# A change to a kernel

A Trainium2 kernel in Tile for eight cores. Each change is traced through the code before it is run; then its result is given, and at the end why.

## The inputs

From the reference program:

~~~python
kernel_name = 'mk_seq_preln_d1_jaxref_r4_4589a2'
~~~

The reference program's inputs, by name, type and shape, before any split over the cores:

~~~text
L0_attn_hidden_states: bfloat16 [4, 512, 512]
L0_attn_Wq: bfloat16 [512, 1024]
L0_attn_Wk: bfloat16 [512, 1024]
L0_attn_Wv: bfloat16 [512, 2048]
L0_attn_Wg: bfloat16 [512, 2048]
L0_attn_Ws: bfloat16 [512, 1024]
L0_attn_Wo: bfloat16 [2048, 512]
L0_attn_g_norm_weight: bfloat16 [128]
L0_ffn_gate_w: bfloat16 [512, 1536]
L0_ffn_up_w: bfloat16 [512, 1536]
L0_ffn_down_w: bfloat16 [1536, 512]
L0_ffn_gate_scale: bfloat16 [1536]
L0_ffn_up_scale: bfloat16 [1536]
L0_ffn_down_scale: bfloat16 [512]
~~~

## The kernel

This version passes the check below.

~~~python
import concourse.bass as bass
import concourse.tile as tile
from concourse import mybir
from concourse.libnrt import logical_to_physical_core_id, get_dma_mask_from_physical
from concourse.masks import make_identity
F32 = mybir.dt.float32
BF16 = mybir.dt.bfloat16
I16 = mybir.dt.int16
ACTF = mybir.ActivationFunctionType
ALU = mybir.AluOpType
AX = mybir.AxisListType
ALL8 = ("core_a", "core_b", "hbm")
P = 128
T = 512
D = 512
NC = 4
NP = 4
EPS = 1e-5
def input_shard_spec():
    return {
        "L0_attn_hidden_states": (("core_a", "core_b"), None, None),
        "L0_attn_Wq": (None, "hbm"),
        "L0_attn_Wk": (None, "hbm"),
        "L0_attn_Wv": (None, "hbm"),
        "L0_attn_Wg": (None, "hbm"),
        "L0_attn_Ws": (None, "hbm"),
        "L0_attn_Wo": ("hbm", None),
        "L0_ffn_gate_w": ("hbm", ("core_a", "core_b")),
        "L0_ffn_up_w": ("hbm", ("core_a", "core_b")),
        "L0_ffn_down_w": (None, ALL8),
        "L0_ffn_gate_scale": (("core_a", "core_b"),),
        "L0_ffn_up_scale": (("core_a", "core_b"),),
        "L0_ffn_down_scale": (ALL8,),
    }
def chip_peer(arm, rank):
    logical = arm.logical - arm.logical % 8 + rank
    node = int(arm) // 128 * 128
    phys = None
    for k in range(8):
        cand = type(arm)(int(arm) - int(arm) % 8 + k, n=arm_n(arm))
        if cand.logical == logical:
            phys = cand
    assert phys is not None and phys.pa.rid == arm.pa.rid
    mask = get_dma_mask_from_physical((int(arm) - node), (int(phys) - node))
    return phys.pa.pnc, phys.pa.rid, mask
def arm_n(arm):
    return 128
def kernel(tc: tile.TileContext, ins: dict, outs: list) -> None:
    nc = tc.nc
    out = outs[0]
    x_d = ins["L0_attn_hidden_states"]
    groups = [list(range(8))]
    pid = nc.vector.partition_id()
    PE = mybir.EngineType.PE
    with (
        tc.sbuf_pool(name="const", bufs=1) as cp,
        tc.sbuf_pool(name="wk", bufs=2) as wk,
        tc.psum_pool(name="ps", bufs=6) as ps,
        tc.psum_pool(name="pst", bufs=1) as pst,
    ):
        nc.scalar.preload_act_table_set("silu_and_others")
        xb = cp.tile([P, NC, D], BF16, name="xb")
        wg = cp.tile([P, 4, 1024], BF16, name="wg")
        wq = cp.tile([P, 4, 512], BF16, name="wq")
        wkk = cp.tile([P, 4, 512], BF16, name="wkk")
        ws = cp.tile([P, 4, 512], BF16, name="ws")
        wv = cp.tile([P, 4, 1024], BF16, name="wv")
        wo = cp.tile([P, 8, 512], BF16, name="wo")
        gn = cp.tile([P, 1], BF16, name="gn")
        FW = 2304
        fw = cp.tile([P, FW], BF16, name="fw")
        fs = cp.tile([P, 832], BF16, name="fs")
        for c in range(NC):
            nc.sync.dma_start(out=xb[:, c, :], in_=x_d[0, c * P:(c + 1) * P, :])
        nc.sync.dma_start(out=wkk[:], in_=ins["L0_attn_Wk"][:].rearrange("(k p) n -> p k n", p=P))
        nc.sync.dma_start(out=wq[:], in_=ins["L0_attn_Wq"][:].rearrange("(k p) n -> p k n", p=P))
        wg_v = ins["L0_attn_Wg"][:].rearrange("(k p) n -> p k n", p=P)
        for n in range(2):
            nc.sync.dma_start(out=wg[:, :, n * 512:(n + 1) * 512], in_=wg_v[:, :, n * 512:(n + 1) * 512])
        nc.sync.dma_start(out=ws[:], in_=ins["L0_attn_Ws"][:].rearrange("(k p) n -> p k n", p=P))
        nc.sync.dma_start(out=fw[:, 0:768].rearrange("p (k n) -> p k n", k=2),
                          in_=ins["L0_ffn_gate_w"][:].rearrange("(k p) n -> p k n", p=P))
        nc.sync.dma_start(out=fw[:, 768:1536].rearrange("p (k n) -> p k n", k=2),
                          in_=ins["L0_ffn_up_w"][:].rearrange("(k p) n -> p k n", p=P))
        nc.sync.dma_start(out=fw[:, 1536:2304].rearrange("p (t d) -> p t d", t=12),
                          in_=ins["L0_ffn_down_w"][:].rearrange("(t p) d -> p t d", p=P))
        nc.sync.dma_start(out=fs[:, 0:384], in_=ins["L0_ffn_gate_scale"][:].unsqueeze(0).to_broadcast([P, 384]))
        nc.sync.dma_start(out=fs[:, 384:768], in_=ins["L0_ffn_up_scale"][:].unsqueeze(0).to_broadcast([P, 384]))
        nc.sync.dma_start(out=fs[:, 768:832], in_=ins["L0_ffn_down_scale"][:].unsqueeze(0).to_broadcast([P, 64]))
        nc.sync.dma_start(out=wv[:], in_=ins["L0_attn_Wv"][:].rearrange("(k p) n -> p k n", p=P))
        nc.sync.dma_start(out=gn[:], in_=ins["L0_attn_g_norm_weight"][:].rearrange("(p o) -> p o", o=1))
        nc.sync.dma_start(out=wo[:], in_=ins["L0_attn_Wo"][:].rearrange("(h p) n -> p h n", p=P))
        ident = cp.tile([P, P], BF16, name="ident")
        make_identity(nc, ident[:])
        mhalf = cp.tile([P, 8], F32, name="mhalf")
        nc.gpsimd.memset(mhalf[:], -0.5)
        oneb = cp.tile([P, 1], F32, name="oneb")
        nc.gpsimd.memset(oneb[:], 1.0)
        epsb = cp.tile([P, 1], F32, name="epsb")
        nc.gpsimd.memset(epsb[:], EPS)
        ones = cp.tile([P, P], BF16, name="ones")
        nc.gpsimd.memset(ones[:], 1.0)
        mask = cp.tile([P, P], BF16, name="mask")
        nc.gpsimd.affine_select(out=mask[:], in_=ones[:], pattern=[[1, P]],
                                compare_op=ALU.is_ge, fill=0.0, base=0, channel_multiplier=-1)
        def psum(name, dt=F32):
            return ps.tile([P, 512 if dt == F32 else 1024], dt, name=name, tag="pp")
        def layernorm(src, dst, n=P):
            st = wk.tile([P, 6], F32, name="ln_st")
            mv = wk.tile([P, 2], F32, name="ln_mv")
            rs = wk.tile([P, 1], F32, name="ln_rs")
            nc.vector.bn_stats(out=st[0:n], in_=src)
            nc.vector.bn_aggr(out=mv[0:n], in_=st[0:n])
            nc.gpsimd.tensor_scalar(out=rs[0:n], in0=mv[0:n, 1:2], scalar1=EPS, scalar2=None, op0=ALU.add)
            nc.gpsimd.tensor_tensor(out=rs[0:n], in0=rs[0:n], in1=mhalf[0:n, 0:1], op=ALU.pow)
            nc.vector.tensor_scalar(out=dst, in0=src, scalar1=mv[0:n, 0:1], scalar2=rs[0:n],
                                    op0=ALU.subtract, op1=ALU.mult)
        warm = psum("warm")
        for _ in range(8):
            nc.tensor.matmul(warm[:, 0:128], lhsT=ones[:], rhs=ones[:], start=True, stop=True)
            nc.tensor.matmul(warm[:, 0:512].rearrange("p (a b) -> p a b", a=4), lhsT=ones[:],
                             rhs=ones[:].unsqueeze(1).to_broadcast([P, 4, P]), start=True, stop=True)
        xnT = cp.tile([P, 4, T], BF16, name="xnT")
        for c in range(NC):
            xn = wk.tile([P, D], BF16, name="xn")
            layernorm(xb[:, c, :], xn[:])
            pt = psum("pt", BF16)
            for k in range(4):
                nc.tensor.transpose(pt[:, k * P:(k + 1) * P], xn[:, k * P:(k + 1) * P], ident[:])
            nc.scalar.activation(out=xnT[:, :, c * P:(c + 1) * P],
                                 in_=pt[:, 0:512].rearrange("p (k t) -> p k t", k=4), func=ACTF.Copy)
        qT = cp.tile([P, NP, T], BF16, name="qT")
        kT = cp.tile([P, NP, T], BF16, name="kT")
        psH = pst.tile([P, 512], F32, name="psH")
        psH2 = pst.tile([P, 512], F32, name="psH2")
        eacc = cp.tile([P, 512], BF16, name="eacc")
        part = cp.tile([P, NC, 512], BF16, name="part")
        recv0 = cp.tile([P, 512], BF16, name="recv0")
        recvh = [cp.tile([64, 2, 512], BF16, name=f"recvh{i}") for i in range(2)]
        osend = [cp.tile([P, 512 if g == 0 else 256], BF16, name=f"osend{g}") for g in range(3)]
        gath = [cp.tile([P, 8, 512 if g == 0 else 256], BF16, name=f"gath{g}") for g in range(3)]
        every = cp.tile([P, 8, FW], BF16, name="every")
        gnf = cp.tile([P, 1], F32, name="gnf")
        nc.vector.tensor_copy(out=gnf[:], in_=gn[:])
        st_prev = [None, None]
        sgT = cp.tile([P, 8, T], BF16, name="sgT")
        mb = mask[:].unsqueeze(1).to_broadcast([P, NP, P])
        CH = [dict() for _ in range(NC)]
        def g_heads(h0, h1):
            for h in range(h0, h1):
                pg = psum("pg")
                for k in range(4):
                    nc.tensor.matmul(pg[:], lhsT=wg[:, k, h * P:(h + 1) * P], rhs=xnT[:, k, :],
                                     start=k == 0, stop=k == 3)
                nc.scalar.activation(out=sgT[:, h, :], in_=pg[:], func=ACTF.Silu)
        def sl(c):
            return slice(c * P, (c + 1) * P)
        def st_s(c):
            pe = psum("pe")
            for k in range(4):
                nc.tensor.matmul(pe[:], lhsT=xnT[:, k, sl(c)], rhs=ws[:, k, :], start=k == 0, stop=k == 3)
            E = wk.tile([P, 512], BF16, name="E")
            es = wk.tile([P, 512], F32, name="es", bufs=1)
            nc.vector.tensor_scalar(out=es[:], in0=pe[:], scalar1=-32.0, scalar2=32.0, op0=ALU.max, op1=ALU.min)
            nc.scalar.activation(out=E[:], in_=es[:], func=ACTF.Exp)
            CH[c]["E"] = E
        def st_qk(c):
            tk = sl(c)
            for w, dst, isq in ((wkk, kT, False), (wq, qT, True)):
                pq = psum("pq")
                for p in range(NP):
                    for k in range(4):
                        nc.tensor.matmul(pq[:, p * P:(p + 1) * P], lhsT=w[:, k, p * P:(p + 1) * P], rhs=xnT[:, k, tk],
                                         start=k == 0, stop=k == 3)
                pv3 = pq[:].rearrange("p (a t) -> p a t", a=NP)
                if isq and c:
                    nc.scalar.activation(out=dst[:, :, tk], in_=pv3, func=ACTF.Copy, scale=0.125)
                elif isq:
                    nc.vector.tensor_scalar(out=dst[:, :, tk], in0=pv3, scalar1=0.125, scalar2=None, op0=ALU.mult)
                elif c:
                    nc.scalar.activation(out=dst[:, :, tk], in_=pv3, func=ACTF.Copy)
                else:
                    nc.vector.tensor_copy(out=dst[:, :, tk], in_=pv3)
        def st_s1(c):
            tk = sl(c)
            s1 = [psum("s1a"), psum("s1b")]
            with tc.manual_schedule(engines={PE}):
                for p in range(NP):
                    for e in range(2):
                        r = slice(e * 64, (e + 1) * 64)
                        nc.tensor.matmul(s1[e][:, p * P:(p + 1) * P], lhsT=kT[r, p, tk], rhs=qT[r, p, tk],
                                         start=True, stop=True)
            A1 = [wk.tile([P, NP, P], BF16, name=f"A1{e}") for e in range(2)]
            for e in range(2):
                nc.scalar.activation(out=A1[e][:], in_=s1[e][:].rearrange("p (a t) -> p a t", a=NP), func=ACTF.Copy)
                nc.gpsimd.affine_select(out=A1[e][:], in_=A1[e][:], pattern=[[0, NP], [1, P]],
                                        compare_op=ALU.is_ge, fill=0.0, base=0, channel_multiplier=-1)
            CH[c]["A1"] = A1
        def st_z(c):
            E = CH[c]["E"]
            pz_ = psum("pz")
            nc.tensor.matmul(pz_[:], lhsT=mask[:], rhs=E[:], start=True, stop=c == 0)
            if c:
                nc.tensor.matmul(pz_[:], lhsT=ones[:], rhs=eacc[:], start=False, stop=True)
            rz = wk.tile([P, 512], F32, name="rz")
            nc.scalar.activation(out=rz[:], in_=pz_[:], func=ACTF.Ln)
            nc.scalar.activation(out=rz[:], in_=rz[:], func=ACTF.Exp, scale=-1.0)
            if c == 0:
                nc.gpsimd.tensor_copy(out=eacc[:], in_=E[:])
            elif c < 3:
                nc.gpsimd.tensor_tensor(out=eacc[:], in0=eacc[:], in1=E[:], op=ALU.add)
            CH[c]["rz"] = rz
        def st_et(c):
            E = CH[c]["E"]
            pet = psum("pet", BF16)
            for p in range(NP):
                nc.tensor.transpose(pet[:, p * P:(p + 1) * P], E[:, p * P:(p + 1) * P], ident[:])
            ET = wk.tile([P, NP, P], BF16, name="ET")
            nc.vector.tensor_copy(out=ET[:], in_=pet[:, 0:512].rearrange("p (a t) -> p a t", a=NP))
            CH[c]["ET"] = ET
        def st_v(c):
            V = wk.tile([P, 1024], BF16, name="V")
            for n in range(2):
                pv = psum("pv")
                for k in range(4):
                    nc.tensor.matmul(pv[:], lhsT=xnT[:, k, sl(c)], rhs=wv[:, k, n * 512:(n + 1) * 512],
                                     start=k == 0, stop=k == 3)
                nc.scalar.activation(out=V[:, n * 512:(n + 1) * 512], in_=pv[:], func=ACTF.Copy)
            CH[c]["V"] = V
        def st_h(c):
            if c == 3:
                return
            E = CH[c]["E"]
            pk = psum("pk", BF16)
            for p in range(NP):
                nc.tensor.transpose(pk[:, p * P:(p + 1) * P], kT[:, p, sl(c)], ident[:])
            kt_ = wk.tile([P, 512], BF16, name="kt_")
            nc.vector.tensor_copy(out=kt_[:], in_=pk[:, 0:512])
            with tc.manual_schedule(engines={PE}):
                for h in range(8):
                    p, e = h // 2, h % 2
                    r = slice(e * 64, (e + 1) * 64)
                    nc.tensor.matmul(psH[r, p * 64:(p + 1) * 64], lhsT=kt_[:, h * 64:(h + 1) * 64],
                                     rhs=E[:, h * 64:(h + 1) * 64], start=c == 0 and p == 0, stop=c == 2,
                                     skip_group_check=True)
            hs = wk.tile([P, 256], BF16, name="hs")
            nc.scalar.activation(out=hs[:], in_=psH[:, 0:256], func=ACTF.Copy)
            CH[c]["hs"] = hs
        def st_h2(c):
            if c == 3:
                return
            E, V = CH[c]["E"], CH[c]["V"]
            with tc.manual_schedule(engines={PE}):
                for h in range(8):
                    p, e = h // 2, h % 2
                    r = slice(e * 64, (e + 1) * 64)
                    nc.tensor.matmul(psH2[r, p * P:(p + 1) * P], lhsT=E[:, h * 64:(h + 1) * 64],
                                     rhs=V[:, h * P:(h + 1) * P], start=c == 0 and p == 0, stop=c == 2,
                                     skip_group_check=True)
            h2s = wk.tile([P, 512], BF16, name="h2s")
            nc.scalar.activation(out=h2s[:], in_=psH2[:], func=ACTF.Copy)
            CH[c]["h2s"] = h2s
        def st_ok(c):
            tk = sl(c)
            E, A1, rz = CH[c]["E"], CH[c]["A1"], CH[c]["rz"]
            pok = [psum("pok0"), psum("pok1")]
            with tc.manual_schedule(engines={PE}):
                if c:
                    hs = CH[c - 1]["hs"]
                    for p in range(NP):
                        for e in range(2):
                            r = slice(e * 64, (e + 1) * 64)
                            nc.tensor.matmul(pok[e][:, p * 64:(p + 1) * 64], lhsT=qT[r, p, tk],
                                             rhs=hs[r, p * 64:(p + 1) * 64], start=p == 0, stop=False,
                                             skip_group_check=True)
                for p in range(NP):
                    for e in range(2):
                        o = p * P + e * 64
                        CH[c]["ok_mm"] = nc.tensor.matmul(pok[e][:, p * 64:(p + 1) * 64], lhsT=A1[e][:, p, :],
                                                          rhs=E[:, o:o + 64], start=c == 0 and p == 0, stop=True,
                                                          skip_group_check=True).ins
            okn = wk.tile([P, 512], F32, name="okn")
            for e in range(2):
                nc.vector.tensor_tensor(out=okn[:].rearrange("t (p e m) -> t p e m", e=2, m=64)[:, :, e, :],
                                        in0=pok[e][:, 0:256].rearrange("t (p m) -> t p m", m=64),
                                        in1=rz[:].rearrange("t (p e m) -> t p e m", e=2, m=64)[:, :, e, :], op=ALU.mult)
            mx = wk.tile([P, 8], F32, name="mx")
            ok3 = okn[:].rearrange("p (h m) -> p h m", h=8)
            nc.vector.tensor_reduce(out=mx[:], in_=ok3, axis=AX.X, op=ALU.max)
            nc.vector.tensor_tensor(out=ok3, in0=ok3, in1=mx[:].unsqueeze(2).to_broadcast([P, 8, 64]),
                                    op=ALU.subtract)
            ee = wk.tile([P, 512], F32, name="ee")
            nc.scalar.activation(out=ee[:], in_=okn[:], func=ACTF.Exp)
            L = wk.tile([P, 8], F32, name="L")
            nc.vector.tensor_reduce(out=L[:], in_=ee[:].rearrange("p (h m) -> p h m", h=8), axis=AX.X, op=ALU.add)
            nc.vector.reciprocal(out=L[:], in_=L[:])
            PZ = wk.tile([P, 512], BF16, name="PZ")
            nc.gpsimd.tensor_tensor(out=okn[:], in0=ee[:], in1=rz[:], op=ALU.mult)
            nc.vector.tensor_tensor(out=PZ[:].rearrange("p (h m) -> p h m", h=8), in0=ok3,
                                    in1=L[:].unsqueeze(2).to_broadcast([P, 8, 64]), op=ALU.mult)
            CH[c]["PZ"] = PZ
        def st_pzt(c):
            PZ = CH[c]["PZ"]
            ppt = psum("ppt", BF16)
            for p in range(NP):
                nc.tensor.transpose(ppt[:, p * P:(p + 1) * P], PZ[:, p * P:(p + 1) * P], ident[:])
            PZT = wk.tile([P, NP, P], BF16, name="PZT")
            nc.vector.tensor_copy(out=PZT[:], in_=ppt[:, 0:512].rearrange("p (a t) -> p a t", a=NP))
            CH[c]["PZT"] = PZT
        def st_s2(c):
            ET, PZT = CH[c]["ET"], CH[c]["PZT"]
            s2 = [psum("s2a"), psum("s2b")]
            with tc.manual_schedule(engines={PE}):
                for p in range(NP):
                    for e in range(2):
                        r = slice(e * 64, (e + 1) * 64)
                        nc.tensor.matmul(s2[e][:, p * P:(p + 1) * P], lhsT=ET[r, p, :], rhs=PZT[r, p, :],
                                         start=True, stop=True)
            A2 = [wk.tile([P, NP, P], BF16, name=f"A2{e}") for e in range(2)]
            for e in range(2):
                nc.vector.tensor_tensor(out=A2[e][:], in0=s2[e][:].rearrange("p (a t) -> p a t", a=NP),
                                        in1=mb, op=ALU.mult)
            CH[c]["A2"] = A2
        def st_ov(c):
            tk = sl(c)
            V, A2, PZT = CH[c]["V"], CH[c]["A2"], CH[c]["PZT"]
            pov = [psum("pov0"), psum("pov1")]
            with tc.manual_schedule(engines={PE}):
                if c:
                    h2s = CH[c - 1]["h2s"]
                    for p in range(NP):
                        for e in range(2):
                            r = slice(e * 64, (e + 1) * 64)
                            nc.tensor.matmul(pov[e][:, p * P:(p + 1) * P], lhsT=h2s[r, p * P:(p + 1) * P],
                                             rhs=PZT[r, p, :], start=p == 0, stop=False, skip_group_check=True)
                for e in range(2):
                    for p in range(NP):
                        h = 2 * p + e
                        nc.tensor.matmul(pov[e][:, p * P:(p + 1) * P], lhsT=V[:, h * P:(h + 1) * P], rhs=A2[e][:, p, :],
                                         start=c == 0 and p == 0, stop=True, skip_group_check=True)
            og = [wk.tile([P, 512], BF16, name=f"og{e}") for e in range(2)]
            sqs = []
            for e in range(2):
                sq = wk.tile([P, 512], BF16, name="sq")
                sqs.append(sq)
                nc.scalar.activation(out=sq[:], in_=pov[e][:], func=ACTF.Square)
                nc.vector.scalar_tensor_tensor(
                    out=og[e][:].rearrange("v (p t) -> v p t", p=NP), in0=pov[e][:].rearrange("v (p t) -> v p t", p=NP),
                    scalar=gnf[:], in1=sgT[:].rearrange("v (p e) t -> v p e t", e=2)[:, :, e, tk],
                    op0=ALU.mult, op1=ALU.mult)
            CH[c]["og"], CH[c]["sq"] = og, sqs
        def st_rms(c):
            og = CH[c]["og"]
            for e in range(2):
                pss = psum("pss")
                nc.tensor.matmul(pss[:], lhsT=ones[:], rhs=CH[c]["sq"][e][:], start=True, stop=True)
                rl = wk.tile([P, 512], F32, name="rl")
                nc.scalar.activation(out=rl[:], in_=pss[:], func=ACTF.Ln, scale=1.0 / 128, bias=epsb[:])
                rr = wk.tile([P, 512], BF16, name="rr")
                nc.scalar.activation(out=rr[:], in_=rl[:], func=ACTF.Exp, scale=-0.5)
                nc.vector.tensor_tensor(out=og[e][:], in0=og[e][:], in1=rr[:], op=ALU.mult)
        def st_wo(c):
            og = CH[c]["og"]
            py = psum("py")
            with tc.manual_schedule(engines={PE}):
                for e in range(2):
                    for p in range(NP):
                        nc.tensor.matmul(py[:], lhsT=og[e][:, p * P:(p + 1) * P], rhs=wo[:, 2 * p + e, :],
                                         start=e == 0 and p == 0, stop=e == 1 and p == 3)
            nc.vector.scalar_tensor_tensor(out=part[:, c, :], in0=xb[:, c, :], scalar=0.5, in1=py[:],
                                           op0=ALU.mult, op1=ALU.add)
        def ffn_weights():
            ex = cp.tile([P, FW], BF16, name="ex")
            for j in range(3):
                s = slice(j * 768, (j + 1) * 768)
                nc.vector.tensor_scalar(out=ex[:, s].bitcast(I16), in0=fw[:, s].bitcast(I16), scalar1=0x7F80,
                                        scalar2=None, op0=ALU.bitwise_and)
                nc.vector.tensor_scalar(out=ex[:, s], in0=ex[:, s], scalar1=2.0 ** -6, scalar2=24.0,
                                        op0=ALU.max, op1=ALU.mult)
                nc.vector.tensor_tensor(out=fw[:, s], in0=fw[:, s], in1=ex[:, s], op=ALU.add)
                nc.vector.tensor_tensor(out=fw[:, s], in0=fw[:, s], in1=ex[:, s], op=ALU.subtract)
                rep, n, so = (2, 384, j * 384) if j < 2 else (12, 64, 768)
                nc.vector.tensor_tensor(
                    out=fw[:, s].rearrange("p (r n) -> p r n", r=rep),
                    in0=fw[:, s].rearrange("p (r n) -> p r n", r=rep),
                    in1=fs[:, so:so + n].unsqueeze(1).to_broadcast([P, rep, n]), op=ALU.mult)
            with tc.collective(replica_groups=groups, shared_outs=[every[:]], sems=1, alternate_barrier_sems=True) as cc:
                inc = cc.remote_dma_broadcast_einops(every[:], fw[:], remote_sem=cc.sems[0], repeat="R p f -> S p R f")
                cc.wait_inc(cc.sems[0], inc, acquire=[every[:]])
        def engines(arm, src, dst):
            base = int(arm) - int(arm) % 8
            a = [type(arm)(base + k, n=128) for k in range(8) if type(arm)(base + k, n=128).logical % 8 == src][0]
            return bin(chip_peer(a, dst)[2]).count("1")
        def exchange0():
            with tc.collective(replica_groups=groups, shared_outs=[recv0[:]], sems=1, alternate_barrier_sems=True) as cc:
                for arm in tc.SwitchCoreId([mybir.EngineType.Pool], n=128):
                    rank = arm.logical % 8
                    pnc, rid, m = chip_peer(arm, rank ^ 1)
                    cc.remote_dma(recv0[:], part[:, 1 - rank % 2, :], remote_sem=cc.sems[0],
                                  pid=pnc, routing_id=rid, dma_engine_mask=m)
                    n_eng = engines(arm, rank ^ 1, rank)
                cc.wait_inc(cc.sems[0], n_eng, acquire=[recv0[:]], expected_ns=1500)
        def exchange_half(c):
            rv = recvh[c - 2]
            with tc.collective(replica_groups=groups, shared_outs=[rv[:]], sems=1, alternate_barrier_sems=True) as cc:
                for arm in tc.SwitchCoreId([mybir.EngineType.Pool], n=128):
                    rank = arm.logical % 8
                    for d in (rank ^ 1, rank):
                        pnc, rid, m = chip_peer(arm, d)
                        cc.remote_dma(rv[:, int(d == rank), :], part[(d % 2) * 64:(d % 2) * 64 + 64, c, :],
                                      remote_sem=cc.sems[0], pid=pnc, routing_id=rid, dma_engine_mask=m)
                    n_eng = engines(arm, rank ^ 1, rank) + engines(arm, rank, rank)
                cc.wait_inc(cc.sems[0], n_eng, acquire=[rv[:]], expected_ns=1500)
        FF = [dict(), dict(), dict()]
        NT = (128, 64, 64)
        def ffn_in(g):
            n = NT[g]
            x1 = cp.tile([P, 512], F32, name=f"x1{g}")
            if g == 0:
                nc.vector.tensor_tensor(out=x1[:], in0=part[:, bass.ds(pid % 2, 1), :].rearrange("p o f -> p (o f)"),
                                        in1=recv0[:], op=ALU.add)
            else:
                nc.vector.tensor_tensor(out=x1[0:n, :], in0=recvh[g - 1][:, 0, :], in1=recvh[g - 1][:, 1, :], op=ALU.add)
            xn2 = wk.tile([P, 512], BF16, name="xn2")
            layernorm(x1[0:n, :], xn2[0:n, :], n)
            pt = psum("pt2", BF16)
            for k in range(4):
                nc.tensor.transpose(pt[:, k * n:(k + 1) * n], xn2[0:n, k * P:(k + 1) * P], ident[0:n, 0:n])
            x2T = wk.tile([P, 4, n], BF16, name=f"x2T{n}")
            nc.scalar.activation(out=x2T[:], in_=pt[:, 0:4 * n].rearrange("p (k t) -> p k t", k=4), func=ACTF.Copy)
            if g:
                nc.sync.dma_start(out=x1[64:128, 0:256], in_=x1[0:64, 256:512])
            hT = cp.tile([P, 12 * n], BF16, name=f"hT{g}")
            FF[g].update(x1=x1, x2T=x2T, hT=hT)
        def gu_mm(g, gu, q):
            n = NT[g]
            pgu = psum("pgu")
            per = 512 // n
            for i in range(min(per, 12 - q * per)):
                ct = q * per + i
                rp, j = ct // 3, ct % 3
                for k in range(4):
                    o = gu * 768 + (k % 2) * 384 + j * 128
                    nc.tensor.matmul(pgu[:, i * n:(i + 1) * n], lhsT=every[:, 2 * rp + k // 2, o:o + P],
                                     rhs=FF[g]["x2T"][:, k, :], start=k == 0, stop=k == 3)
            return pgu
        def cols(g, q):
            return slice(q * 512, min((q + 1) * 512, 12 * NT[g]))
        gs_all = wg[:].rearrange("p k n -> p (k n)")[:, 0:1536]
        def ffn_gate0(q):
            pg = gu_mm(0, 0, q)
            b = slice((q % 2) * 1024, (q % 2 + 1) * 1024)
            gc = wkk[:].rearrange("p k n -> p (k n)")[:, b].bitcast(F32)
            ge = wq[:].rearrange("p k n -> p (k n)")[:, b].bitcast(F32)
            nc.vector.tensor_scalar(out=gc, in0=pg[:], scalar1=-80.0, scalar2=None, op0=ALU.max)
            nc.scalar.activation(out=ge, in_=gc, func=ACTF.Exp, scale=-1.0)
            nc.scalar.activation(out=ge, in_=ge, func=ACTF.Ln, bias=oneb[:])
            nc.scalar.activation(out=ge, in_=ge, func=ACTF.Exp, scale=-1.0)
            nc.gpsimd.tensor_tensor(out=gs_all[:, cols(0, q)], in0=gc, in1=ge, op=ALU.mult)
        def ffn_up0(q):
            pu = gu_mm(0, 1, q)
            nc.vector.tensor_tensor(out=FF[0]["hT"][:, cols(0, q)], in0=pu[:], in1=gs_all[:, cols(0, q)], op=ALU.mult)
        def ffn_gu(g, q):
            cs = cols(g, q)
            w = cs.stop - cs.start
            pg = gu_mm(g, 0, q)
            slu = wk.tile([P, 512], BF16, name="slu")
            nc.scalar.activation(out=slu[:, 0:w], in_=pg[:, 0:w], func=ACTF.Silu)
            pu = gu_mm(g, 1, q)
            nc.vector.tensor_tensor(out=FF[g]["hT"][:, cs], in0=pu[:, 0:w], in1=slu[:, 0:w], op=ALU.mult)
        def ffn_down(g):
            n, hT, x1 = NT[g], FF[g]["hT"], FF[g]["x1"]
            py = psum("pyf")
            if g == 0:
                for ct in range(12):
                    nc.tensor.matmul(py[:], lhsT=hT[:, ct * n:(ct + 1) * n],
                                     rhs=every[:, :, 1536 + ct * 64:1536 + (ct + 1) * 64], start=ct == 0, stop=ct == 11)
                nc.vector.tensor_tensor(out=osend[g][:], in0=py[:], in1=x1[:], op=ALU.add)
            else:
                with tc.manual_schedule(engines={PE}):
                    for ct in range(12):
                        for hf in range(2):
                            nc.tensor.matmul(py[hf * 64:(hf + 1) * 64, 0:256], lhsT=hT[:, ct * n:(ct + 1) * n],
                                             rhs=every[:, 4 * hf:4 * hf + 4, 1536 + ct * 64:1536 + (ct + 1) * 64],
                                             start=ct == 0, stop=ct == 11, skip_group_check=True)
                nc.vector.tensor_tensor(out=osend[g][:], in0=py[:, 0:256], in1=x1[:, 0:256], op=ALU.add)
        def gather(g):
            gs, outs_ = (g,), [gath[g][:]]
            with tc.collective(replica_groups=groups, shared_outs=outs_, sems=1, alternate_barrier_sems=True) as cc:
                for arm in tc.SwitchCoreId([mybir.EngineType.Pool], n=128):
                    rank = arm.logical % 8
                    pnc, rid, m = chip_peer(arm, 0)
                    for g in gs:
                        cc.remote_dma(gath[g][:, rank, :], osend[g][:], remote_sem=cc.sems[0],
                                      pid=pnc, routing_id=rid, dma_engine_mask=m)
                    if rank == 0:
                        tot = len(gs) * sum(engines(arm, r, 0) for r in range(8))
                        cc.wait_inc(cc.sems[0], tot, acquire=outs_, expected_ns=3300 if g == 0 else 2000)
            for g in gs:
                for r in range(2):
                    gr = gath[g][:].rearrange("p (b r) f -> p b r f", r=2)[:, :, r, :]
                    if g == 0:
                        nc.sync.dma_start(out=out[:, r * P:(r + 1) * P, :].rearrange("b p f -> p b f"), in_=gr)
                    else:
                        t0 = (g + 1) * P + r * 64
                        for hf in range(2):
                            (nc.scalar if hf and g == 2 else nc.sync).dma_start(
                                out=out[:, t0:t0 + 64, hf * 256:(hf + 1) * 256].rearrange("b t f -> t b f"),
                                in_=gr[hf * 64:(hf + 1) * 64])
        for g in range(3):
            for r in range(8):
                tc.keep_in_program_order(nc.gpsimd.memset(gath[g][:, r, :], 0.0))
        st_qk(0)
        g_heads(0, 8)
        st_s1(0)
        ffn_weights()
        pre = tc.keep_in_program_order(nc.scalar.preload_act_table_set("natural_log_exp_and_others"))
        with tc.issue_after(pre.ins):
            st_s(0), st_v(0), st_z(0), st_et(0), st_h(0)
            st_ok(0), st_s(1), st_qk(1), st_s1(1), st_v(1)
            st_pzt(0), st_z(1), st_et(1), st_s2(0), st_h2(0), st_s(2), st_ov(0)
            st_ok(1), st_rms(0), st_qk(2), st_s1(2), st_wo(0)
            st_pzt(1), st_h(1), st_z(2), st_et(2), st_s2(1), st_h2(1), st_v(2), st_ov(1)
            st_ok(2), st_rms(1), st_s(3), st_qk(3), st_s1(3), st_wo(1)
            exchange0()
            st_pzt(2), st_h(2), st_z(3), st_et(3), st_s2(2), st_h2(2), st_v(3), st_ov(2)
            st_ok(3)
            st_rms(2)
            with tc.issue_after(CH[3]["ok_mm"]):
                ffn_in(0)
            ffn_gate0(0), st_wo(2)
            exchange_half(2)
            ffn_gate0(1)
            st_pzt(3)
            ffn_gate0(2)
            st_s2(3)
            ffn_up0(0), ffn_up0(1)
            st_ov(3)
            ffn_up0(2)
            st_rms(3)
            ffn_down(0)
            st_wo(3)
            exchange_half(3)
            pre2 = tc.keep_in_program_order(nc.scalar.preload_act_table_set("silu_and_others"))
            with tc.issue_after(pre2.ins):
                ffn_in(1)
                for q in range(2):
                    ffn_gu(1, q)
                ffn_in(2)
                gather(0)
                ffn_down(1)
                gather(1)
                for q in range(2):
                    ffn_gu(2, q)
                ffn_down(2)
                gather(2)
~~~

## The check

Each version is built for the chip and then run in the instruction-level simulator with its race detector on. The run must end, and the outputs must be finite and agree with the reference within bounds. A version can fail by a data race, a semaphore race, a deadlock, NaN or inf, wrong values, a read of memory that it has not written, or a refusal by the build. The simulator fills memory that was never written with NaN and refuses most reads of bytes that still belong to an earlier tile. Tile gives a tile its slot at its first write; tiles of one tag take their slots in the order in which the code first writes them, while other ready work may be reordered; a deadlock over slots is found when the kernel is built.

## Change 1, to the kernel above

~~~diff
--- before.py
+++ after.py
@@ -51,7 +51,7 @@
     x_d = ins["L0_attn_hidden_states"]
     groups = [list(range(8))]
     pid = nc.vector.partition_id()
-    PE = mybir.EngineType.PE
+    PE, DVE, POOL = mybir.EngineType.PE, mybir.EngineType.DVE, mybir.EngineType.Pool
     with (
         tc.sbuf_pool(name="const", bufs=1) as cp,
         tc.sbuf_pool(name="wk", bufs=2) as wk,
@@ -105,25 +105,30 @@
                                 compare_op=ALU.is_ge, fill=0.0, base=0, channel_multiplier=-1)
         def psum(name, dt=F32):
             return ps.tile([P, 512 if dt == F32 else 1024], dt, name=name, tag="pp")
-        def layernorm(src, dst, n=P):
-            st = wk.tile([P, 6], F32, name="ln_st")
-            mv = wk.tile([P, 2], F32, name="ln_mv")
-            rs = wk.tile([P, 1], F32, name="ln_rs")
+        def ln_stats(src, n=P):
+            st = wk.tile([P, 6], F32, name="ln_st", bufs=4)
+            mv = wk.tile([P, 2], F32, name="ln_mv", bufs=4)
+            rs = wk.tile([P, 1], F32, name="ln_rs", bufs=4)
             nc.vector.bn_stats(out=st[0:n], in_=src)
             nc.vector.bn_aggr(out=mv[0:n], in_=st[0:n])
             nc.gpsimd.tensor_scalar(out=rs[0:n], in0=mv[0:n, 1:2], scalar1=EPS, scalar2=None, op0=ALU.add)
             nc.gpsimd.tensor_tensor(out=rs[0:n], in0=rs[0:n], in1=mhalf[0:n, 0:1], op=ALU.pow)
+            return mv, rs
+        def ln_apply(src, dst, mr, n=P):
+            mv, rs = mr
             nc.vector.tensor_scalar(out=dst, in0=src, scalar1=mv[0:n, 0:1], scalar2=rs[0:n],
                                     op0=ALU.subtract, op1=ALU.mult)
         warm = psum("warm")
-        for _ in range(8):
+        for _ in range(6):
             nc.tensor.matmul(warm[:, 0:128], lhsT=ones[:], rhs=ones[:], start=True, stop=True)
             nc.tensor.matmul(warm[:, 0:512].rearrange("p (a b) -> p a b", a=4), lhsT=ones[:],
                              rhs=ones[:].unsqueeze(1).to_broadcast([P, 4, P]), start=True, stop=True)
         xnT = cp.tile([P, 4, T], BF16, name="xnT")
-        for c in range(NC):
-            xn = wk.tile([P, D], BF16, name="xn")
-            layernorm(xb[:, c, :], xn[:])
+        def ln1_apply(c, mr):
+            xn = wk.tile([P, D], BF16, name="xn", bufs=4)
+            ln_apply(xb[:, c, :], xn[:], mr)
+            return xn
+        def ln1_tr(c, xn):
             pt = psum("pt", BF16)
             for k in range(4):
                 nc.tensor.transpose(pt[:, k * P:(k + 1) * P], xn[:, k * P:(k + 1) * P], ident[:])
@@ -164,9 +169,11 @@
             nc.vector.tensor_scalar(out=es[:], in0=pe[:], scalar1=-32.0, scalar2=32.0, op0=ALU.max, op1=ALU.min)
             nc.scalar.activation(out=E[:], in_=es[:], func=ACTF.Exp)
             CH[c]["E"] = E
-        def st_qk(c):
+        def st_qk(c, which=None):
             tk = sl(c)
             for w, dst, isq in ((wkk, kT, False), (wq, qT, True)):
+                if which is not None and isq != which:
+                    continue
                 pq = psum("pq")
                 for p in range(NP):
                     for k in range(4):
@@ -218,15 +225,16 @@
             ET = wk.tile([P, NP, P], BF16, name="ET")
             nc.vector.tensor_copy(out=ET[:], in_=pet[:, 0:512].rearrange("p (a t) -> p a t", a=NP))
             CH[c]["ET"] = ET
-        def st_v(c):
-            V = wk.tile([P, 1024], BF16, name="V")
-            for n in range(2):
+        def st_v(c, ns=(0, 1)):
+            if 0 in ns:
+                CH[c]["V"] = wk.tile([P, 1024], BF16, name="V")
+            V = CH[c]["V"]
+            for n in ns:
                 pv = psum("pv")
                 for k in range(4):
                     nc.tensor.matmul(pv[:], lhsT=xnT[:, k, sl(c)], rhs=wv[:, k, n * 512:(n + 1) * 512],
                                      start=k == 0, stop=k == 3)
                 nc.scalar.activation(out=V[:, n * 512:(n + 1) * 512], in_=pv[:], func=ACTF.Copy)
-            CH[c]["V"] = V
         def st_h(c):
             if c == 3:
                 return
@@ -422,7 +430,7 @@
             else:
                 nc.vector.tensor_tensor(out=x1[0:n, :], in0=recvh[g - 1][:, 0, :], in1=recvh[g - 1][:, 1, :], op=ALU.add)
             xn2 = wk.tile([P, 512], BF16, name="xn2")
-            layernorm(x1[0:n, :], xn2[0:n, :], n)
+            ln_apply(x1[0:n, :], xn2[0:n, :], ln_stats(x1[0:n, :], n), n)
             pt = psum("pt2", BF16)
             for k in range(4):
                 nc.tensor.transpose(pt[:, k * n:(k + 1) * n], xn2[0:n, k * P:(k + 1) * P], ident[0:n, 0:n])
@@ -468,63 +476,84 @@
             nc.scalar.activation(out=slu[:, 0:w], in_=pg[:, 0:w], func=ACTF.Silu)
             pu = gu_mm(g, 1, q)
             nc.vector.tensor_tensor(out=FF[g]["hT"][:, cs], in0=pu[:, 0:w], in1=slu[:, 0:w], op=ALU.mult)
-        def ffn_down(g):
+        def ffn_down(g, sub=1):
             n, hT, x1 = NT[g], FF[g]["hT"], FF[g]["x1"]
-            py = psum("pyf")
             if g == 0:
+                py = psum("pyf")
                 for ct in range(12):
                     nc.tensor.matmul(py[:], lhsT=hT[:, ct * n:(ct + 1) * n],
                                      rhs=every[:, :, 1536 + ct * 64:1536 + (ct + 1) * 64], start=ct == 0, stop=ct == 11)
                 nc.vector.tensor_tensor(out=osend[g][:], in0=py[:], in1=x1[:], op=ALU.add)
-            else:
+                return
+            w = 256 // sub
+            for u in range(sub):
+                py = psum("pyf")
+                cs = slice(u * w, (u + 1) * w)
                 with tc.manual_schedule(engines={PE}):
                     for ct in range(12):
                         for hf in range(2):
-                            nc.tensor.matmul(py[hf * 64:(hf + 1) * 64, 0:256], lhsT=hT[:, ct * n:(ct + 1) * n],
-                                             rhs=every[:, 4 * hf:4 * hf + 4, 1536 + ct * 64:1536 + (ct + 1) * 64],
+                            r0 = 4 * hf + u * 4 // sub
+                            nc.tensor.matmul(py[hf * 64:(hf + 1) * 64, 0:w], lhsT=hT[:, ct * n:(ct + 1) * n],
+                                             rhs=every[:, r0:r0 + 4 // sub, 1536 + ct * 64:1536 + (ct + 1) * 64],
                                              start=ct == 0, stop=ct == 11, skip_group_check=True)
-                nc.vector.tensor_tensor(out=osend[g][:], in0=py[:, 0:256], in1=x1[:, 0:256], op=ALU.add)
-        def gather(g):
-            gs, outs_ = (g,), [gath[g][:]]
-            with tc.collective(replica_groups=groups, shared_outs=outs_, sems=1, alternate_barrier_sems=True) as cc:
-                for arm in tc.SwitchCoreId([mybir.EngineType.Pool], n=128):
-                    rank = arm.logical % 8
-                    pnc, rid, m = chip_peer(arm, 0)
-                    for g in gs:
-                        cc.remote_dma(gath[g][:, rank, :], osend[g][:], remote_sem=cc.sems[0],
+                nc.vector.tensor_tensor(out=osend[g][:, cs], in0=py[:, 0:w], in1=x1[:, cs], op=ALU.add)
+        def gather(g, sub=1):
+            w = (512 if g == 0 else 256) // sub
+            gv = gath[g][:].rearrange("p r f -> p (r f)")
+            pieces = [gv[:, u * 8 * w:(u + 1) * 8 * w].rearrange("p (r f) -> p r f", r=8) for u in range(sub)]
+            with tc.collective(replica_groups=groups, shared_outs=[gath[g][:]], sems=sub, alternate_barrier_sems=True) as cc:
+                for u in range(sub):
+                    for arm in tc.SwitchCoreId([mybir.EngineType.Pool], n=128):
+                        rank = arm.logical % 8
+                        pnc, rid, m = chip_peer(arm, 0)
+                        cc.remote_dma(pieces[u][:, rank, :], osend[g][:, u * w:(u + 1) * w], remote_sem=cc.sems[u],
                                       pid=pnc, routing_id=rid, dma_engine_mask=m)
-                    if rank == 0:
-                        tot = len(gs) * sum(engines(arm, r, 0) for r in range(8))
-                        cc.wait_inc(cc.sems[0], tot, acquire=outs_, expected_ns=3300 if g == 0 else 2000)
-            for g in gs:
+                        if rank == 0:
+                            tot = sum(engines(arm, r, 0) for r in range(8))
+                            cc.wait_inc(cc.sems[u], tot, acquire=[pieces[u]], expected_ns=3300 if g == 0 else 2000)
+            for u in range(sub):
                 for r in range(2):
-                    gr = gath[g][:].rearrange("p (b r) f -> p b r f", r=2)[:, :, r, :]
+                    gr = pieces[u].rearrange("p (b r) f -> p b r f", r=2)[:, :, r, :]
                     if g == 0:
                         nc.sync.dma_start(out=out[:, r * P:(r + 1) * P, :].rearrange("b p f -> p b f"), in_=gr)
                     else:
                         t0 = (g + 1) * P + r * 64
                         for hf in range(2):
                             (nc.scalar if hf and g == 2 else nc.sync).dma_start(
-                                out=out[:, t0:t0 + 64, hf * 256:(hf + 1) * 256].rearrange("b t f -> t b f"),
+                                out=out[:, t0:t0 + 64, hf * 256 + u * w:hf * 256 + (u + 1) * w].rearrange("b t f -> t b f"),
                                 in_=gr[hf * 64:(hf + 1) * 64])
-        for g in range(3):
-            for r in range(8):
-                tc.keep_in_program_order(nc.gpsimd.memset(gath[g][:, r, :], 0.0))
-        st_qk(0)
+        with tc.manual_schedule(engines={PE, DVE, POOL}):
+            mr = [ln_stats(xb[:, c, :]) for c in range(3)]
+            xn = [ln1_apply(0, mr[0])]
+            ln1_tr(0, xn[0])
+            mr.append(ln_stats(xb[:, 3, :]))
+            xn.append(ln1_apply(1, mr[1]))
+            ln1_tr(1, xn[1])
+            st_qk(0, False)
+            xn.append(ln1_apply(2, mr[2]))
+            ln1_tr(2, xn[2])
+            xn.append(ln1_apply(3, mr[3]))
+            st_qk(0, True)
+            ln1_tr(3, xn[3])
+            for g in range(3):
+                for r in range(8):
+                    nc.gpsimd.memset(gath[g][:, r, :], 0.0)
+        st_qk(1)
         g_heads(0, 8)
         st_s1(0)
         ffn_weights()
         pre = tc.keep_in_program_order(nc.scalar.preload_act_table_set("natural_log_exp_and_others"))
         with tc.issue_after(pre.ins):
             st_s(0), st_v(0), st_z(0), st_et(0), st_h(0)
-            st_ok(0), st_s(1), st_qk(1), st_s1(1), st_v(1)
+            st_ok(0), st_s(1), st_s1(1), st_v(1), st_qk(2)
             st_pzt(0), st_z(1), st_et(1), st_s2(0), st_h2(0), st_s(2), st_ov(0)
-            st_ok(1), st_rms(0), st_qk(2), st_s1(2), st_wo(0)
-            st_pzt(1), st_h(1), st_z(2), st_et(2), st_s2(1), st_h2(1), st_v(2), st_ov(1)
-            st_ok(2), st_rms(1), st_s(3), st_qk(3), st_s1(3), st_wo(1)
+            st_ok(1), st_rms(0), st_s1(2), st_v(2), st_wo(0)
+            st_pzt(1), st_h(1), st_z(2), st_et(2), st_s2(1), st_h2(1), st_qk(3), st_ov(1)
+            st_ok(2), st_rms(1), st_s(3), st_s1(3), st_wo(1)
             exchange0()
-            st_pzt(2), st_h(2), st_z(3), st_et(3), st_s2(2), st_h2(2), st_v(3), st_ov(2)
+            st_pzt(2), st_h(2), st_z(3), st_et(3), st_s2(2), st_h2(2), st_v(3, (0,)), st_ov(2)
             st_ok(3)
+            st_v(3, (1,))
             st_rms(2)
             with tc.issue_after(CH[3]["ok_mm"]):
                 ffn_in(0)
@@ -552,5 +581,5 @@
                 gather(1)
                 for q in range(2):
                     ffn_gu(2, q)
-                ffn_down(2)
-                gather(2)
+                ffn_down(2, 2)
+                gather(2, 2)
~~~

### Trace

1. Hunks in the diff's order.
 - `PE, DVE, POOL` names engines only.
 - `layernorm` splits into `ln_stats`/`ln_apply`; tags `ln_st`, `ln_mv`, `ln_rs` go from 2 slots to 4. Warm-up falls from 8 to 6 trips.
 - The LN1 loop becomes `ln1_apply`/`ln1_tr`; tag `xn` goes from 2 slots to 4.
 - `st_qk` gains `which`; `st_v` gains `ns`.
 - `ffn_in` calls the split layernorm.
 - `ffn_down` gains `sub` (columns of `pyf`, `every`, `osend`); `gather` gains `sub` (views of `gath`, `sems=sub`).
 - The start moves into a manual schedule on PE, DVE and Pool, with the `gath` memsets inside it. `st_qk(1..3)`, `st_v(2)` and half of `st_v(3)` move.
 - The tail calls `ffn_down(2, 2)` and `gather(2, 2)`.

2. Layernorm operands. `mr` holds four `(mv, rs)` pairs. Three are made before the first apply, and the fourth after it. With 4 slots none waits on another. `rs` is written by Pool's add and pow from `mv` and `mhalf`, whose memset precedes in program order, and `ln_apply` reads both as per-partition scalars. Every operand is SBUF, legal for Pool. Closed by `bufs=4`.

3. Does the manual order on three engines close a cycle? DVE order is stats 0, 1, 2, apply 0, stats 3, apply 1, the kT copy, apply 2, apply 3, the qT scale. Pool order is rs 0, 1, 2, 3, then memsets. PE order is transposes 0, 1, K of chunk 0, transposes 2, Q of chunk 0, transposes 3. Apply 0 needs rs 0, already ahead on Pool. K of chunk 0 needs `xnT` chunk 0, copied by ACT from `pt` of chunk 0. Each wait points at an earlier statement, so there is no cycle.

4. PSUM slots. Tag "pp" has 6 slots: warm, pt0, pt1, pq, pt2, pq, pt3. The seventh first write needs the slot of `warm`, which has no reader and is free after its last matmul. `psH` and `psH2` take one bank each, so 8 banks in all, unchanged. Closed.

5. `which`: the loop pairs are `(wkk, kT, False)` and `(wq, qT, True)`; `False` keeps only K and `True` only Q. Both run for chunk 0 before `st_s1(0)`. Chunk 1's `st_qk(1)` stands before `st_s1(1)`, chunk 2's before `st_s1(2)`, chunk 3's before `st_s1(3)`. `st_h(1)` reads kT of chunk 1, also written by then. Closed.

6. V slots: 2. V2 takes V0's slot at `st_v(2)`; the last reader of V0 is `st_ov(0)`, one line earlier. V3 takes V1's slot; `st_ov(1)` and `st_h2(1)` are earlier. The second half of V3 is written by `st_v(3, (1,))` before `st_ov(3)`. `CH[3]["V"]` exists because `0 in ns` ran first. Closed by statement order.

7. `ffn_down(2, 2)`: w=128. For u=0, r0 is 0 and 4 for hf 0, 1; for u=1, r0 is 2 and 6. Two ranks of 64 columns give N=128, matching `py[.., 0:128]`. `x1[:, cs]` takes columns 0:128 and 128:256; rows 64:128 of them are filled by the DMA in `ffn_in`. The two hf halves start different partition quadrants, so their clears are independent by the PSUM page of the Trainium skill. Each u takes its own tile. Closed.

8. `gather(2, 2)`: w=128, and `gv` is 2048 columns. Piece 0 is 0:1024 and piece 1 is 1024:2048, each 8 rows of 128, disjoint. Each has its own semaphore and the full engine count from 8 ranks. Rank 0 waits for piece 0 between its two sends; the other ranks do not wait, so all increments for piece 0 arrive. The output takes columns `hf * 256 + u * 128` onward, matching `osend` columns. The memsets cover all of `gath`. For g=0 and 1, `sub=1` gives the old view. Closed.

9. SBUF space. Is there room for the four enlarged tags? First the before-version, bytes per partition, with small tiles padded to 32.
 - cp weights: xb 4096, wg 8192, wq, wkk and ws 12288, wv 8192, wo 8192, fw 4608, fs 1664: 47232.
 - ident, ones, mask 768; gn, mhalf, oneb, epsb, gnf 160: 48160.
 - xnT, qT, kT 12288; eacc 1024; part 4096; recv0 1024; recvh 4096; osend 2048; gath 16384: 40960, running 89120.
 - every 36864, sgT 8192, ex 4608, x1 6144, hT 6144: 61952, running 151072.

10. wk, two slots unless stated: stats 192, xn 2048, E 2048, es 2048 (one slot), A1 4096, rz 4096, ET 2048, V 4096, kt_ 2048, hs 1024, h2s 2048: 25792. Then okn 4096, mx 64, ee 4096, L 64, PZ 2048, PZT 2048, A2 4096, og 4096, sq 2048, rl 4096, rr 2048, xn2 2048, x2T128 2048, x2T64 1024, slu 2048: 35968. wk sums to 61760. The total before is 151072 + 61760 = 212832.

11. The limit. The SBUF page of the Trainium skill gives 224 KiB active less 16 KiB of DMA-descriptor scratch, about 208 KiB, or 212992. The passing version fits with 160 bytes over.
 The change adds 2 × 1024 for `xn` and 3 × 2 × 32 = 192 for the stats, 2240 in all, giving 215072. That is 2080 bytes past 212992. Does any hunk give bytes back? No tile is dropped, no `bufs` is lowered, and `gv` and `pieces` are views. The names in `cp` are all distinct, so nothing shares a slot there. Even without padding the stats, the 2048 bytes of `xn` alone exceed the spare bytes.

12. Weighing. Scheduling, slots, indices and semaphores close. What remains is space: `xn = wk.tile([P, D], BF16, name="xn", bufs=4)` pushes the pools over the usable partition by about 2 KiB, on every schedule and before anything runs. The doubt is whether the builder's exact limit is the 208 KiB figure, which is given as approximate. The before total sitting just beneath it makes that figure plausible. The forecast is that the build refuses the kernel for lack of SBUF space.

Verdict before the run: the build refuses it (chance of passing: 30 in 100).

### Result

The version was refused by the build.

~~~text
ValueError: Not enough space for pool "wk" with 62.5 kb per partition, max_allocated=0 in MemoryType.SB. There was 60.3125 kb per partition left
Pool allocated at kernel.py:69
~~~

## Trying a fix

Steps 9 to 11 of the trace found this overflow. The message's 62.5 kb for pool "wk" is 64000 bytes, their 61760 plus the added 2240; the 60.3125 kb left is exactly 61760, so the earlier version filled the room and all 2240 bytes must be found.

~~~diff
--- before.py
+++ after.py
@@ -430,10 +430,10 @@
             else:
                 nc.vector.tensor_tensor(out=x1[0:n, :], in0=recvh[g - 1][:, 0, :], in1=recvh[g - 1][:, 1, :], op=ALU.add)
-            xn2 = wk.tile([P, 512], BF16, name="xn2")
+            xn2 = wk.tile([P, 512], BF16, name="xn", bufs=4)
             ln_apply(x1[0:n, :], xn2[0:n, :], ln_stats(x1[0:n, :], n), n)
             pt = psum("pt2", BF16)
             for k in range(4):
                 nc.tensor.transpose(pt[:, k * n:(k + 1) * n], xn2[0:n, k * P:(k + 1) * P], ident[0:n, 0:n])
-            x2T = wk.tile([P, 4, n], BF16, name=f"x2T{n}")
+            x2T = wk.tile([P, 4, n], BF16, name=f"x2T{n}", bufs=1 if g == 0 else 2)
             nc.scalar.activation(out=x2T[:], in_=pt[:, 0:4 * n].rearrange("p (k t) -> p k t", k=4), func=ACTF.Copy)
             if g:
~~~

Sharing the four xn slots removes the 2048 bytes of tag xn2, and x2T128, written only once, drops 1024. The pool falls to 60928 bytes, 832 below the room left. The LN1 tiles end at early transposes, so their reuse in ffn_in points backwards and closes no cycle. The space sum is firm; the remaining doubt is a fault hidden behind it, in the manual start or the split gather. Chance of passing: 77 in 100.

The patched version passed the check.

The pass confirms that "wk" now fits in the 60.3125 kb left, and that no second fault stood behind the refusal in the check; the patched version was not run on a chip. The patch cures the fault and keeps the whole change. It gives up the separate `xn2` slots, and `x2T128` loses a slot it never used. One two-slot tag for both `x2T` sizes, in place of the lowered `bufs`, would also save 1024 bytes. Neither changed line is enough alone: they save 2048 and 1024 bytes, and 2240 are needed.

## Why change 1 failed

The rule is the builder's own: a pool must fit in what remains of the partition after the pools before it, whatever the schedule. The SBUF page of the Trainium skill gives about 208 KiB usable. By the message's figure for the room left, the pools filled it exactly before the change, so the added slots for `xn` and the layernorm statistics had nowhere to go.

On a chip. The build refuses this version, so no program exists and nothing reaches a chip.

The trace in hindsight. Steps 9 to 11 decided it, and the cause is the real one; the sum for `wk` and the growth are exact.

Step 11 is false in "fits with 160 bytes over": by the message nothing was over. "2080 bytes past" should be 2240. The listed tiles fall 160 bytes short of the 208 KiB figure; likely something unlisted or a slightly lower limit accounts for that.

Step 8 is false in "Rank 0 waits for piece 0 between its two sends": `cc.wait_inc` without `block_collective=True` executes nothing there and holds later accesses to the acquired piece, not the second send.

The result settles the doubt of step 12 over whether the pools fit. It does not give the builder's total limit, only the room left for "wk". The patched version's pass bears out that the schedule, the slots and the split gather hold in the check.

To carry over. When a change raises `bufs`, adds a tag or enlarges a tag's largest tile, sum the added padded bytes, subtract what the change frees, and compare the rest with the spare space of the passing kernel; here that space was zero.
